# A change to a kernel

A Trainium2 kernel in raw Bass. Each change is traced through the code before it is run; then its result is given, and at the end why.

## The inputs

From the reference program:

~~~python
kernel_name = 'mk_decoder_preln_d1_seqx_r4_7512d7'
~~~

The reference program's inputs, by name, type and shape:

~~~text
x: float32 [1, 2048, 256]
ctx_1024: float32 [1, 1601, 256]
L0_attn_W1_q: float32 [64, 512]
L0_attn_W2_q: float32 [64, 512]
L0_attn_W1_k: float32 [64, 256]
L0_attn_W2_k: float32 [64, 256]
L0_attn_Wv: float32 [256, 256]
L0_attn_bv: float32 [256]
L0_attn_Wo: float32 [256, 256]
L0_attn_bo: float32 [256]
L0_xattn_Wq: float32 [256, 256]
L0_xattn_Wk: float32 [256, 256]
L0_xattn_Wv: float32 [256, 256]
L0_xattn_Wo: float32 [256, 256]
L0_xattn_bo: float32 [256]
L0_ffn_gate_query: float32 [16, 256]
L0_ffn_log_temp: float32 []
L0_ffn_w1: float32 [16, 256, 1024]
L0_ffn_b1: float32 [16, 1024]
L0_ffn_w2: float32 [16, 1024, 256]
L0_ffn_b2: float32 [16, 256]
~~~

## The kernel

This version passes the check below. Parts that the changes do not touch are left out, as marked.

~~~python
from contextlib import ExitStack
import concourse.bass as bass
import numpy as np
from concourse import mybir
F32 = mybir.dt.float32
BF16 = mybir.dt.bfloat16
U32 = mybir.dt.uint32
I32 = mybir.dt.int32
ALU = mybir.AluOpType
ACT = mybir.ActivationFunctionType
AX_X = mybir.AxisListType.X
P = 128
T = 2048
D = 256
DK = D // P
S = 1601
H = 16
DH = D // H
VW = DH + 1
VB = H * VW + (32 - VW)
VP = 288
NC = 6
TB = T // P
TILE = 512
NT = T // TILE
BPT = TILE // P
SB = -(-S // P)
SP = 1604
ST = -(-S // TILE)
E = 16
CAP = 64
FF = 1024
NSLOT = 8
NCH = P // E
CHUNK = T // NCH
NB1 = 5
NONES = 8
NG4 = 4 * NT
KEYS = [(0, 401), (401, 400), (801, 400), (1201, 400)]
EPS = 1e-5
SINK_ITERS = 6
LSCALE = 6.0 ** -0.5
BF16_ONES = float(np.array([0x3F803F80], np.uint32).view(np.float32)[0])
Q_PAIRS = [(0, 1), (0, 2), (0, 3), (1, 2), (1, 3), (2, 3)]
K_PAIRS = [(2, 3), (3, 1), (1, 2), (0, 3), (2, 0), (0, 1)]
Q_SLOTS = (0, 1, 0, 1, 2, 0)
K_SLOTS = (0, 0, 1, 1, 0, 2)
NS = len(Q_SLOTS)
W = dict(start=0.252, hungry=2.38, fed=0.0138, act_near=0.2601, max=2.2344, max_ahead=0.05, max_from=72.59,
         max_end=8.352, prep=0.7203, x=0.8092, lines=0.6125, ctx=1.4858, keys=0.045, early_ctx=0.2835,
         early_lines=9.408, early_x=5.6, ones=0.756, query=0.294, weights=0.003, late=1.5249)
def build_plan():
    quads, first = [], {}
# ... lines 54 to 62 left out
    def load_x(kind, j):
        use = [(b, len(owner) + b - BPT * j) for b in range(BPT * j, BPT * j + BPT)]
        for b, u in use:
            owner.append((kind, b))
            loads_of[kind, b] = u
        return use
    def prep(j):
        use = load_x("prep", j)
        s = [("x_load", "prep", b, u) for b, u in use] + [("stats", "prep", b, u) for b, u in use] + [("carry", j)]
        for n, (b, u) in enumerate(use):
            s += [("norm", "prep", b, u)]
            if n >= 2:
                s += [("project", use[n - 2][0])]
            s += [("x_turn", "prep", b, u)]
        return s + [("project", use[-2][0]), ("project", use[-1][0]), ("carry_out", j)]
# ... lines 78 to 92 left out
    def query(j):
        use = load_x("query", j)
        s = [("x_load", "query", b, u) for b, u in use] + [("stats", "query", b, u) for b, u in use]
        for b, u in use:
            s += [("norm", "query", b, u), ("x_turn", "query", b, u)]
        return s + [("x_query", j, m) for m in range(DK)]
# ... lines 99 to 125 left out
    at = {}
    free = dict.fromkeys(("PE", "DVE", "ACT", "POOL", "SP", "DMA"), 0.0)
    free["shape"] = ""
    LAG, LAND, SWITCH = 0.15, 2.3, 0.11
# ... lines 130 to 133 left out
    def self_share(n):
        kind, j, g, i, _ = quads[n]
        return 1.0 - max(0, i - BPT * j) / BPT if kind == "self" else 1.0
# ... lines 137 to 297 left out
    G_STEPS = ("ctx_k", "ctx_v", "x_turn", "project", "line_turn", "o_turn", "a_turn", "out_proj", "x_query", "max",
# ... lines 299 to 312 left out
        for engine, us, before, event, lag in work(step):
# ... lines 314 to 333 left out
    def weight(name, step):
        if name in ("scores", "pv"):
            return W["hungry"] if free["ACT"] - free["PE"] < W["act_near"] else W["fed"]
        if name == "max":
            want = (done["pv"] - W["max_from"]) / (n_quads - W["max_end"] - W["max_from"])
            return W["max"] if done["max"] < want * len(max_steps) else W["max_ahead"]
        early = ("lines_in", 1, 1) not in at
        if early and name in ("ctx", "lines", "x"):
            return W["early_" + name]
        if name == "x":
            return W["prep"] if ("lines_in", NT - 1, 1) not in at else W["x"]
        return W[name]
# ... lines 346 to 357 left out
        best = None
# ... lines 359 to 394 left out
def decoder_layer(nc, x, ctx_t, w_self, w_o, w_xq, w_xk, w_xv, w_xo, bv, bo, xbo, gate_t, log_temp, w1, b1, w2, b2, out):
    PLAN, QUADS, G_USE = build_plan()
    n_plan = len(PLAN)
    where = {s: n for n, s in enumerate(PLAN)}
    line_d = nc.dram_tensor("line_d", (2, 3, H * NC, T), BF16, kind="Internal").ap()
    xk_d = nc.dram_tensor("xk_d", (3, D, SP), BF16, kind="Internal").ap()
    xq_d = nc.dram_tensor("xq_d", (3, D, T), BF16, kind="Internal").ap()
    shift_d = nc.dram_tensor("shift_d", (NG4, 3, 4, TILE), BF16, kind="Internal").ap()
    x1_d = nc.dram_tensor("x1_d", (T, D), F32, kind="Internal").ap()
    xn_d = nc.dram_tensor("xn_d", (T, D), F32, kind="Internal").ap()
    affin_d = nc.dram_tensor("affin_d", (T, E), F32, kind="Internal").ap()
    ctx = ExitStack()
    with ctx:
        def sb(name, shape, dt=F32):
            return ctx.enter_context(nc.sbuf_tensor(name, shape, dt))
        def sem(name):
            return ctx.enter_context(nc.semaphore(name))
# ... lines 412 to 441 left out
        o_region = sb("o_region", [P, 4 * TILE])
# ... lines 443 to 458 left out
        shift_t = sb("shift_t", [3 * H, TILE], BF16)
# ... lines 460 to 465 left out
        bv_sb = sb("bv_sb", [P, D])
        bo_sb = sb("bo_sb", [P, D])
        xbo_sb = sb("xbo_sb", [P, D])
        ident = sb("ident", [P, P])
# ... lines 470 to 481 left out
        affin = logits
        affin_r = sink.rearrange("p b e -> p (b e)")
        chunk_v = o_region[:, 0:CHUNK]
        best_v = o_region[:, CHUNK:CHUNK + CAP]
        best_i = o_region[:, CHUNK + CAP:CHUNK + 2 * CAP].bitcast(U32)
        best_f = o_region[:, CHUNK + 2 * CAP:CHUNK + 3 * CAP]
        cand_v = o_region[0:E, 512:512 + NCH * CAP]
        cand_i = o_region[0:E, 1024:1024 + NCH * CAP]
        tops = shift_t[0:E, :].bitcast(F32)[:, 0:3 * CAP].rearrange("p (a n) -> p a n", a=3)
        chunk_steps = late_region[:, P + 4 * E:P + 4 * E + NCH]
        chunk_base = late_region[:, P + 4 * E + NCH:P + 4 * E + NCH + 1]
        picked_affin = late_region[:, 256:256 + E // 2 * E].rearrange("p (i e) -> p i e", e=E)
        idx_gather = sb("idx_gather", [P, E // 2], U32)
        idx_scatter = sb("idx_scatter", [P, E // 2], U32)
        h_sb = [even_region[:, 0:1024], self_region[:, 0:1024]]
# ... lines 497 to 507 left out
        row_no = bv_sb[:, 0:P]
# ... lines 509 to 514 left out
        ps = [ctx.enter_context(nc.psum_tensor(f"scores{r}", [P, 2, TILE], F32)) for r in range(2)]
        po = ctx.enter_context(nc.psum_tensor("po", [P, TILE], F32))
        pg = [ctx.enter_context(nc.psum_tensor(f"g{r}", [P, TILE], F32)) for r in range(3)]
        s_w = {n: sem(f"w_{n}") for n in ("ctx", "xk", "xv", "self", "bv", "rest")}
        const_ready = sem("const_ready")
        v_ones = sem("v_ones")
        k_ones = sem("k_ones")
        g_full = sem("g_full")
        g_free = sem("g_free")
# ... lines 524 to 550 left out
        router_pe = sem("router_pe")
        picked = sem("picked")
        affin_stored = sem("affin_stored")
        gates_gathered = [sem(f"gates_gathered{i}") for i in range(E // 2)]
        gathered = [sem(f"gathered{i}") for i in range(E // 2)]
        b1_loaded = [sem(f"b1_loaded{r}") for r in range(NB1)]
        b2_loaded = sem("b2_loaded")
        h_turned = sem("h_turned")
        gelu_done = sem("gelu_done")
        marked = sem("marked")
        pair_sums = sem("pair_sums")
        sums_read = sem("sums_read")
        placed = sem("placed")
        mixed = sem("mixed")
        merged = sem("merged")
        y_ready = sem("y_ready")
# ... lines 567 to 569 left out
        def g_at(step):
            return G_USE[step]
# ... lines 572 to 575 left out
        def count_before(test, step):
            return sum(1 for s in PLAN[:where[step]] if test(s))
# ... lines 578 to 594 left out
        def quad_cols(n):
            kind, j, g, i, _ = QUADS[n]
            off = max(0, i - BPT * j) * P if kind == "self" else 0
            rows = min(P, S - i * P) if kind == "cross" else P
            return off, rows
        ctx_splits = sum(1 for s in splits if s[0] == "ctx_k")
        ctx_parts = [-(-ctx_splits // 2), ctx_splits // 2]
        ctx_users = [g_at(s) for s in PLAN if s[0] in ("ctx_k", "ctx_v")]
        NG = len(G_USE)
        tail = ["col_turn", "col_back"] + [("col_sum", it) for it in range(SINK_ITERS)]
        tail += ["aff", "cand_v", "cand_i", "tops", ("xe", 0), ("xe", 1), ("h", 0, 0), ("h", 0, 1), ("xe", 2),
                 ("h", 1, 0), ("h", 1, 1)]
        for i in range(E // 2):
            if i + 3 < E // 2:
                tail += [("xe", i + 3)]
            if i + 2 < E // 2:
                tail += [("h", i + 2, 0), ("h", i + 2, 1)]
            tail += [("y", i)]
        TG = {s: NG + n for n, s in enumerate(tail)}
        def tail_full(dve, name):
            dve.wait_ge(g_full, TG[name] + 1)
            return pg[TG[name] % 3]
        def tail_bank(pe, name):
            pe.wait_ge(g_free, TG[name] - 2)
            return pg[TG[name] % 3]
        def load_w1(eng, e):
            s = e % NSLOT
            eng.dma_start(slots[s][:, 0:2048].rearrange("p (k n) -> p k n", k=2),
                          w1[e].rearrange("(k p) n -> p k n", p=P)).then_inc(w1_loaded[s], 16)
        def load_w2(eng, e):
            s = e % NSLOT
            eng.dma_start(slots[s][:, 2048:4096].rearrange("p (k n) -> p k n", k=8),
                          w2[e].rearrange("(k p) n -> p k n", p=P)).then_inc(w2_loaded[s], 16)
        def load_line_side(eng, j, side):
            cols = slice(j * TILE, (j + 1) * TILE)
            slots_of, dst = ((Q_SLOTS, q_line[j % 2]), (K_SLOTS, k_line[:, :, cols]))[side]
            for s, part in enumerate(slots_of):
                src = line_d[side, part, :, cols].rearrange("(a e c) t -> c e a t", e=2, c=NC)
                for e in range(2):
                    eng.dma_start(dst[64 * e + s * NC:64 * e + (s + 1) * NC, :, :],
                                  src[:, e, :, :]).then_inc(lines_loaded[j], 16)
        block = ctx.enter_context(nc.Block())
        @block.sync
# ... lines 638 to 766 left out
            def load_b1(i):
                for e in range(2):
                    rows = slice(CAP * e, CAP * (e + 1))
                    sp.dma_start(b1_sb[i % NB1][rows, :], b1[2 * i + e].partition_broadcast(CAP)
                                 ).then_inc(b1_loaded[i % NB1], 16)
# ... lines 772 to 785 left out
            def next_w1(i):
                sp.wait_ge(g_free, TG["h", i, 1] + 1)
                if i + NB1 < E // 2:
                    load_b1(i + NB1)
                for e in range(2 * i + NSLOT, 2 * i + 2 + NSLOT):
                    load_w1(sp, e)
# ... lines 792 to 801 left out
        def _(pool):
# ... lines 803 to 810 left out
            for step in PLAN:
# ... lines 812 to 817 left out
                elif kind == "bias":
# ... lines 819 to 822 left out
                    pool.tensor_tensor(xb[:, u % 4, :], xb[:, u % 4, :], (bo_sb if step[1] == "self" else xbo_sb)[:, :],
                                       ALU.add).then_inc(x_biased, 1)
                elif kind == "ones":
                    if step[1] == 3:
                        pool.wait_ge(g_full, max(ctx_users) + 1)
                        for r in range(2):
                            pool.wait_ge(parts_stored[r], 16 * ctx_parts[r])
# ... lines 830 to 839 left out
                elif kind == "scores" and step[1] in mask_no:
# ... lines 841 to 843 left out
                    pool.wait_ge(exp_done, s + 1)
                    d = probs[:, s % 4, :, off:off + P]
                    pool.affine_select(out=d, in_=d, compare_op=ALU.is_ge, fill=0.0, base=0,
                                       pattern=[[0, 2], [1, P]], channel_multiplier=-1).then_inc(mask_done, 1)
            pool.memset(ones[:, :], 1.0).then_inc(const_ready, 1)
            pool.memset(chunk_steps[:, 0:NCH - 1], float(CHUNK)).then_inc(const_ready, 1)
            pool.memset(chunk_steps[:, NCH - 1:NCH], 1.0).then_inc(const_ready, 1)
            pool.wait_ge(const_ready, 8)
            pool.affine_select(out=chunk_steps[:, 0:NCH - 1], in_=chunk_steps[:, 0:NCH - 1], compare_op=ALU.is_ge,
                               fill=0.0, base=-E, pattern=[[-E, NCH - 1]], channel_multiplier=1
                               ).then_inc(const_ready, 1)
            pool.iota(row_no, pattern=[[1, P]], base=0, channel_multiplier=0,
                      allow_small_or_imprecise_dtypes=True).then_inc(const_ready, 1)
            pool.memset(first_half, 1.0).then_inc(const_ready, 1)
            pool.wait_ge(const_ready, 11)
            pool.affine_select(out=first_half, in_=first_half, compare_op=ALU.is_ge, fill=0.0, base=CAP - 1,
                               pattern=[[0, 1]], channel_multiplier=-1).then_inc(const_ready, 1)
            pool.wait_ge(picked, 2)
            pool.wait_ge(affin_stored, 16)
            for r in range(2):
                pool.wait_ge(xn_stored[r], 16 * TB // 2)
            for r in range(4):
                pool.wait_ge(x_stored[r], 16 * x_stores[r])
            def gather_x(i):
                pool.indirect_dma_start(
                    x_e[i], None, xn_d, bass.IndirectOffsetOnAxis(idx_gather[:, i:i + 1], 0)).then_inc(gathered[i], 16)
            gather_x(0)
            gather_x(1)
# ... lines 872 to 878 left out
            for i in range(E // 2):
# ... lines 880 to 882 left out
                pool.indirect_dma_start(
                    out, bass.IndirectOffsetOnAxis(idx_scatter[:, i:i + 1], 0), y_e[i], None,
                    compute_op=ALU.add).then_inc(scattered, 16)
            pool.wait_ge(scattered, 16 * (E // 2))
        @block.scalar
# ... lines 888 to 924 left out
            def gelu(i):
                act.wait_ge(h_turned, i + 1)
                if i >= 2:
                    act.wait_ge(g_full, TG["y", i - 2] + 1)
                act.activation(h_t[i % 2], ps[i % 2][:, :, :].rearrange("p a b -> p (a b)"),
                               ACT.Gelu_apprx_tanh).then_inc(gelu_done, 1)
            def y_out(i):
                act.wait_ge(merged, i + 1)
                act.copy(y_e[i], po[:, 0:D]).then_inc(y_ready, 1)
# ... lines 934 to 941 left out
        def _(dve):
            steps = [0]
            def link(ins):
                steps[0] += 1
                ins.then_inc(dve_step, 1)
                dve.wait_ge(dve_step, steps[0])
            def full(step):
                dve.wait_ge(g_full, g_at(step) + 1)
                return pg[g_at(step) % 3]
            def rsqrt(y, v, t):
                yi, vi = y.bitcast(I32), v.bitcast(I32)
                link(dve.tensor_scalar(yi, vi, 1, None, ALU.logical_shift_right))
                link(dve.tensor_scalar(yi, yi, -1.0, float(0x5F3759DF), ALU.mult, ALU.add))
                for _ in range(3):
                    link(dve.tensor_tensor(t, y, y, ALU.mult))
                    link(dve.tensor_tensor(t, t, v, ALU.mult))
                    link(dve.tensor_scalar(t, t, -0.5, 1.5, ALU.mult, ALU.add))
                    link(dve.tensor_tensor(y, y, t, ALU.mult))
            def block_stats(u):
                r = u % 4
                if u >= 4 and loads[u - 4][1] != "self":
                    dve.wait_ge(xn_ready, norm_no[u - 4] + 1)
                link(dve.bn_stats(bn[:, r, :], xb[:, r, :]))
                link(dve.bn_aggr(mv[:, r, :], bn[:, r, :]))
                dve.tensor_scalar(mv[:, r, 1:2], mv[:, r, 1:2], EPS, None, ALU.add).then_inc(var_ready, 1)
            def split(src, parts, n, g_count):
                link(dve.tensor_copy(parts[:, 0, 0:n], src))
                dve.tensor_tensor(rest[:, 0:n], src, parts[:, 0, 0:n], ALU.subtract).then_inc(g_free, 1)
                dve.wait_ge(g_free, g_count)
                link(dve.tensor_copy(parts[:, 1, 0:n], rest[:, 0:n]))
                dve.tensor_tensor(parts[:, 2, 0:n], rest[:, 0:n], parts[:, 1, 0:n],
                                  ALU.subtract).then_inc(parts_ready, 1)
            def parts_free(step):
                n = splits.index(step)
                if n >= 2:
                    dve.wait_ge(parts_stored[n % 2], 16 * (n // 2))
                    dve.wait_ge(parts_ready, n)
                return n % 2
# ... lines 980 to 984 left out
            for step in PLAN:
# ... lines 986 to 1114 left out
                elif kind == "shift":
                    k = step[1]
                    if k:
                        dve.wait_ge(g_full, g_at(("shift_turn", k - 1)) + 1)
                    dve.wait_ge(g_free, g_at(("max", k, BPT - 1, 3, ST - 1)) + 1)
                    f0, f1 = shift_f[:, 0, :, :], shift_f[:, 1, :, :]
                    link(dve.reduce_max(f0, mx[:, k % 2, :, :, :], AX_X))
# ... lines 1122 to 1125 left out
                    dve.tensor_tensor(shift_parts[:, :, 2, :], f0, shift_parts[:, :, 1, :],
                                      ALU.subtract).then_inc(shift_split, 1)
                elif kind == "shift_turn":
                    k = step[1]
                    g = full(step)
                    if k:
                        dve.wait_ge(shift_stored, 16 * k)
                    dve.tensor_copy(shift_t[0:12, :], g[0:12, 0:TILE // 2].bitcast(BF16)).then_inc(g_free, 1)
                elif kind == "gate":
                    b = step[1]
                    g = full(step)
                    dve.tensor_copy(logits[:, b, :], g[:, 0:E]).then_inc(g_free, 1)
            def col_view(ap):
                return ap.rearrange("p b e -> p e b")
            def over_experts(v):
                return v.unsqueeze(2).broadcast_to((P, TB, E))
            def over_blocks(v):
                return v.unsqueeze(1).broadcast_to((P, TB, E))
            row, col = tmp16[:, 0, :], tmp16[:, 1, :]
            dve.wait_ge(const_ready, 6)
            dve.wait_ge(temp_ready, 1)
            link(dve.reciprocal(temp[:, 0:1], temp[:, 1:2]))
            dve.wait_ge(g_free, NG)
            link(dve.tensor_scalar(sink[:, :, :], logits[:, :, :], temp[:, 0:1], None, ALU.mult))
            link(dve.reduce_max(row, sink[:, :, :], AX_X))
            dve.tensor_tensor(sink[:, :, :], sink[:, :, :], over_experts(row), ALU.subtract).then_inc(sink_ready, 1)
            dve.wait_ge(sink_act, 1)
            link(dve.reduce_sum(row, affin[:, :, :], AX_X))
            dve.tensor_copy(tmp16[:, 2, :], row).then_inc(sink_ready, 1)
            dve.wait_ge(sink_act, 2)
            link(dve.tensor_tensor(sink[:, :, :], sink[:, :, :], over_experts(tmp16[:, 3, :]), ALU.subtract))
            dve.reduce_max(col, col_view(sink[:, :, :]), AX_X).then_inc(router_pe, 1)
            g = tail_full(dve, "col_turn")
            dve.reduce_max(turned[:, 1, 0:1], g[0:E, 0:P], AX_X).then_inc(g_free, 1)
            dve.wait_ge(g_free, TG["col_turn"] + 1)
            dve.tensor_scalar(turned[:, 0, :], ones[0:E, :], turned[:, 1, 0:1], None, ALU.mult).then_inc(router_pe, 1)
            g = tail_full(dve, "col_back")
            dve.tensor_tensor(sink[:, :, :], sink[:, :, :], over_blocks(g[:, 0:E]), ALU.subtract).then_inc(g_free, 1)
            dve.wait_ge(sink_act, 3)
            for it in range(SINK_ITERS):
                if it:
                    link(dve.reduce_sum(row, affin[:, :, :], AX_X))
                    link(dve.reciprocal(row, row))
                    link(dve.tensor_tensor(affin[:, :, :], affin[:, :, :], over_experts(row), ALU.mult))
                dve.reduce_sum(col, col_view(affin[:, :, :]), AX_X).then_inc(router_pe, 1)
                g = tail_full(dve, ("col_sum", it))
                dve.reciprocal(col, g[:, 0:E]).then_inc(g_free, 1)
                dve.wait_ge(g_free, TG["col_sum", it] + 1)
                last = dve.tensor_tensor(affin[:, :, :], affin[:, :, :], over_blocks(col), ALU.mult)
                if it < SINK_ITERS - 1:
                    link(last)
                else:
                    last.then_inc(router_pe, 1)
            dve.wait_ge(router_pe, 3 + SINK_ITERS)
            dve.tensor_copy(affin_r.rearrange("p (f c e) -> p c f e", f=2, e=E),
                            affin.rearrange("p (c f) e -> p c f e", f=2)).then_inc(router_pe, 1)
            dve.wait_ge(const_ready, 9)
            link(dve.reduce_sum(chunk_base, chunk_steps, AX_X))
            g = tail_full(dve, "aff")
            dve.tensor_copy(chunk_v, g[:, 0:CHUNK]).then_inc(g_free, 1)
            dve.wait_ge(g_free, TG["aff"] + 1)
            for r in range(CAP // 8):
                eight = slice(8 * r, 8 * r + 8)
                link(dve.max(best_v[:, eight], chunk_v))
                link(dve.max_index(best_i[:, eight], best_v[:, eight], chunk_v))
                if r < CAP // 8 - 1:
                    link(dve.match_replace(out=chunk_v, in_to_replace=best_v[:, eight], in_values=chunk_v,
                                           imm_value=-1.0))
            dve.tensor_scalar(best_f, best_i, chunk_base, None, ALU.add).then_inc(router_pe, 1)
            for name, cand in (("cand_v", cand_v), ("cand_i", cand_i)):
                g = tail_full(dve, name)
                dve.tensor_copy(cand, g[0:E, :]).then_inc(g_free, 1)
            dve.wait_ge(g_free, TG["cand_i"] + 1)
            for r in range(CAP // 8):
                vals = tops[:, 0, 8 * r:8 * r + 8]
                link(dve.max(vals, cand_v))
                link(dve.match_replace(out=cand_v, in_to_replace=vals, in_values=cand_v, imm_value=-1.0))
            link(dve.scalar_tensor_tensor(out=cand_i, in0=cand_v, scalar=-1.0, in1=cand_i, op0=ALU.is_equal,
                                          op1=ALU.mult))
            for r in range(CAP // 8):
                vals = tops[:, 1, 8 * r:8 * r + 8]
                link(dve.max(vals, cand_i))
                if r < CAP // 8 - 1:
                    link(dve.match_replace(out=cand_i, in_to_replace=vals, in_values=cand_i, imm_value=0.0))
            dve.tensor_scalar(tops[:, 2, :], tops[:, 1, :], -1.0, None, ALU.add).then_inc(router_pe, 1)
            g = tail_full(dve, "tops")
            by_pair = g[0:CAP, 0:E].rearrange("p (i e) -> p e i", e=2)
            for e in range(2):
                dve.tensor_copy(idx_gather[CAP * e:CAP * (e + 1), :], by_pair[:, e, :]).then_inc(picked, 1)
            link(dve.tensor_copy(idx_f[0:CAP, :], by_pair[:, 0, :]))
            dve.tensor_copy(idx_f[CAP:P, :], by_pair[:, 1, :]).then_inc(g_free, 1)
            dve.wait_ge(g_free, TG["tops"] + 1)
            dve.wait_ge(const_ready, 12)
            def mark(i):
                if i >= 2:
                    dve.wait_ge(pair_sums, i - 1)
                link(dve.tensor_scalar(marks[i % 2][:, 0:P], ident[:, :], idx_f[:, i:i + 1], None, ALU.mult))
                dve.tensor_scalar(marks[i % 2][:, P:2 * P], row_no, idx_f[:, i:i + 1], None,
                                  ALU.is_equal).then_inc(marked, 1)
            def read_sums(q):
                four = slice(4 * q, 4 * q + 4)
                dve.wait_ge(pair_sums, 4 * q + 4)
                sums = ps[q][:, :, :].rearrange("p a b -> p (a b)").rearrange("p (i n) -> p i n", i=4)
                link(dve.tensor_tensor(mix[:, four, 0:CAP], sums[:, :, 0:CAP],
                                       idx_f[:, four].unsqueeze(2).broadcast_to((P, 4, CAP)), ALU.is_equal))
                dve.scalar_tensor_tensor(out=unused[:, four, :], in0=sums[:, :, P:2 * P], scalar=0.0,
                                         in1=row_no.unsqueeze(1).broadcast_to((P, 4, P)), op0=ALU.is_equal,
                                         op1=ALU.mult).then_inc(sums_read, 1)
            def place_rows():
                dve.wait_ge(sums_read, 2)
                link(dve.reduce_sum(again, mix[:, :, 0:CAP], AX_X))
                link(dve.reduce_max(spare, unused, AX_X))
                link(dve.tensor_scalar(again, again, first_half, None, ALU.subtract))
                link(dve.tensor_scalar(keep, again, -1.0, 1.0, ALU.mult, ALU.add))
                link(dve.tensor_tensor(mix[:, :, CAP:P], ident[:, CAP:P].unsqueeze(1).broadcast_to((P, E // 2, CAP)),
                                       keep.unsqueeze(2).broadcast_to((P, E // 2, CAP)), ALU.mult))
                link(dve.tensor_tensor(spare, spare, idx_f, ALU.subtract))
                link(dve.tensor_tensor(spare, spare, again, ALU.mult))
                dve.tensor_tensor(idx_scatter[:, :], idx_f, spare, ALU.add).then_inc(placed, 1)
            def expert_in(i):
                g = tail_full(dve, ("xe", i))
                dve.tensor_copy(x_et[i % 2], g[:, 0:DK * P].rearrange("p (k n) -> p k n", k=DK)).then_inc(g_free, 1)
            def hidden(i):
                dve.wait_ge(b1_loaded[i % NB1], 32 * (i // NB1 + 1))
                if i >= 2:
                    dve.wait_ge(h_turned, i - 1)
                for f in range(2):
                    g = tail_full(dve, ("h", i, f))
                    dve.tensor_tensor(h_sb[i % 2][:, f * TILE:(f + 1) * TILE], g[:, :],
                                      b1_sb[i % NB1][:, f * TILE:(f + 1) * TILE], ALU.add).then_inc(g_free, 1)
            def expert_out(i):
                dve.wait_ge(gates_gathered[i], 16)
                for e in range(2):
                    rows = slice(CAP * e, CAP * (e + 1))
                    last = dve.tensor_scalar(mix[rows, i, :], mix[rows, i, :],
                                             picked_affin[rows, i, 2 * i + e:2 * i + e + 1], None, ALU.mult)
                last.then_inc(mixed, 1)
                g = tail_full(dve, ("y", i))
                if i == 0:
                    dve.wait_ge(b2_loaded, 96)
                if i >= 2:
                    dve.wait_ge(merged, i - 1)
                dve.tensor_tensor(y_sum[i % 2], g[:, 0:D], b2_sb[i], ALU.add).then_inc(g_free, 1)
            for i in range(E // 2):
                mark(i)
            expert_in(0)
            expert_in(1)
            read_sums(0)
            read_sums(1)
            hidden(0)
            expert_in(2)
            place_rows()
            hidden(1)
            for i in range(E // 2):
                if i + 3 < E // 2:
                    expert_in(i + 3)
                if i + 2 < E // 2:
                    hidden(i + 2)
                expert_out(i)
        @block.tensor
        def _(pe):
            def bank(step):
                n = g_at(step)
                if n >= 3:
                    pe.wait_ge(g_free, n - 2)
                return pg[n % 3]
            def after(step):
                pe.wait_ge(g_free, g_at(step) + 1)
# ... lines 1294 to 1343 left out
            for step in PLAN:
# ... lines 1345 to 1432 left out
                elif kind == "gate":
# ... lines 1434 to 1436 left out
                    for k in range(DK):
                        mm = pe.matmul(g[:, 0:E], xn_t[:, k, c:c + P], gate_sb[:, k, :],
                                       start=(k == 0), stop=(k == DK - 1))
                mm.then_inc(g_full, 1)
            g = tail_bank(pe, "col_turn")
            pe.wait_ge(router_pe, 1)
            pe.transpose(g[0:E, 0:P], tmp16[:, 1, :], ident[:, :]).then_inc(g_full, 1)
            g = tail_bank(pe, "col_back")
            pe.wait_ge(router_pe, 2)
            pe.matmul(g[:, 0:E], turned[:, 0, :], ident[0:E, 0:E], start=True, stop=True).then_inc(g_full, 1)
            pe.wait_ge(const_ready, 6)
            for it in range(SINK_ITERS):
                g = tail_bank(pe, ("col_sum", it))
                pe.wait_ge(router_pe, 3 + it)
                pe.matmul(g[:, 0:E], ones[:, :], tmp16[:, 1, :], start=True, stop=True).then_inc(g_full, 1)
            g = tail_bank(pe, "aff")
            pe.wait_ge(router_pe, 4 + SINK_ITERS)
            pe.transpose(g[:, 0:P], affin_r[:, 0:P], ident[:, :])
            pe.transpose(g[:, P:2 * P], affin_r[:, P:2 * P], ident[:, :]).then_inc(g_full, 1)
            pe.wait_ge(router_pe, 5 + SINK_ITERS)
            for name, best in (("cand_v", best_v), ("cand_i", best_f)):
                g = tail_bank(pe, name)
                for c in range(NCH):
                    mm = pe.matmul(g[0:E, c * CAP:(c + 1) * CAP], ident[:, c * E:(c + 1) * E], best,
                                   start=True, stop=True)
                mm.then_inc(g_full, 1)
            g = tail_bank(pe, "tops")
            pe.wait_ge(router_pe, 6 + SINK_ITERS)
            pe.transpose(g[0:CAP, 0:E], tops[:, 2, :], ident[0:E, 0:E]).then_inc(g_full, 1)
            def expert_in(i):
                g = tail_bank(pe, ("xe", i))
                pe.wait_ge(gathered[i], 16)
                for k in range(DK):
                    mm = pe.transpose(g[:, k * P:(k + 1) * P], x_e[i][:, k * P:(k + 1) * P], ident[:, :])
                mm.then_inc(g_full, 1)
            def hidden(i):
                for e in range(2):
                    n = 2 * i + e
                    pe.wait_ge(w1_loaded[n % NSLOT], 16 * (n // NSLOT + 1))
                pe.wait_ge(g_free, TG["xe", i] + 1)
                for f in range(2):
                    g = tail_bank(pe, ("h", i, f))
                    for k in range(DK):
                        for e in range(2):
                            w = slots[(2 * i + e) % NSLOT][:, 0:2048].rearrange("p (k n) -> p k n", k=DK)
                            mm = pe.matmul(g[CAP * e:CAP * (e + 1), :], x_et[i % 2][:, k, CAP * e:CAP * (e + 1)],
                                           w[:, k, f * TILE:(f + 1) * TILE], start=(k == 0), stop=(k == DK - 1))
                    mm.then_inc(g_full, 1)
            def turn_hidden(i):
                pe.wait_ge(g_free, TG["h", i, 1] + 1)
                if i >= 2:
                    pe.wait_ge(gelu_done, i - 1)
                else:
                    pe.wait_ge(sums_read, i + 1)
                pt = ps[i % 2][:, :, :].rearrange("p a b -> p (a b)")
                for f in range(8):
                    mm = pe.transpose(pt[:, f * P:(f + 1) * P], h_sb[i % 2][:, f * P:(f + 1) * P], ident[:, :])
                mm.then_inc(h_turned, 1)
            def expert_out(i):
                g = tail_bank(pe, ("y", i))
                pe.wait_ge(gelu_done, i + 1)
                for n in range(2 * i, 2 * i + 2):
                    pe.wait_ge(w2_loaded[n % NSLOT], 16 * (n // NSLOT + 1))
                for f in range(8):
                    for e in range(2):
                        w = slots[(2 * i + e) % NSLOT][:, 2048:4096].rearrange("p (k n) -> p k n", k=8)
                        mm = pe.matmul(g[CAP * e:CAP * (e + 1), 0:D],
                                       h_t[i % 2][:, f * P + CAP * e:f * P + CAP * (e + 1)], w[:, f, :],
                                       start=(f == 0), stop=(f == 7))
                mm.then_inc(g_full, 1)
            def pair_sum(i):
                pe.wait_ge(marked, i + 1)
                pe.matmul(ps[i // 4][:, i % 4 // 2, i % 2 * 2 * P:(i % 2 + 1) * 2 * P], ones[:, :], marks[i % 2],
                          start=True, stop=True).then_inc(pair_sums, 1)
            def merge(i):
                pe.wait_ge(mixed, i + 1)
                pe.wait_ge(g_free, TG["y", i] + 1)
                if i == 0:
                    pe.wait_ge(placed, 1)
                    pe.wait_ge(o_free, len(evacs))
                else:
                    pe.wait_ge(y_ready, i)
                pe.matmul(po[:, 0:D], mix[:, i, :], y_sum[i % 2], start=True, stop=True).then_inc(merged, 1)
            pe.wait_ge(exp_done, 2 * len(QUADS))
            for i in range(E // 2):
                pair_sum(i)
            expert_in(0)
            expert_in(1)
            hidden(0)
            expert_in(2)
            hidden(1)
            turn_hidden(0)
            for i in range(E // 2):
                if i + 1 < E // 2:
                    turn_hidden(i + 1)
                if i:
                    merge(i - 1)
# ... lines 1534 to 1539 left out
def kernel(**inputs):
# ... lines 1541 to 1543 left out
    def turned(name):
        return np.ascontiguousarray(np.asarray(inputs[name]).T)
    def array(name):
        return np.ascontiguousarray(np.asarray(inputs[name]))
# ... lines 1548 to 1569 left out
    args = [nc.dram_tensor(f"in_{n}", a.shape, mybir.dt.from_np(a.dtype), kind="ExternalInput").ap()
            for n, a in layout.items()]
    out = nc.dram_tensor("out", (T, D), F32, kind="ExternalOutput").ap()
# ... lines 1573 to 1576 left out
~~~

## The check

Each version is built for the chip and then run in the instruction-level simulator with its race detector on. The run must end, and the outputs must be finite and agree with the reference within bounds. A version can fail by a data race, a semaphore race, a deadlock, NaN or inf, wrong values, a read of memory that it has not written, or a refusal by the build. The simulator fills memory that was never written with NaN and refuses most reads of bytes that still belong to an earlier tile. The race detector takes semaphore waits and drains, with what follows from them, as order. Queue order serves between TensorE's matmuls and transposes, except in the row-tile case below; on another engine it does not order a compute instruction's write after an earlier compute instruction's read, whatever the distance. It also counts as data races, when nothing orders them, two engines on one PSUM bank and 32-partition quadrant, reads included; two matmuls from different row tiles of one tiling mode into one bank and quadrant; and two Pool instructions in which different Q7 cores both read or both write the same 16 partitions, the cores being counted from each operand's start partition. A wait on an engine's compute instruction covers its earlier compute instructions. Most reads of SBUF or PSUM bytes last written under another tensor's name are refused, padding included.

## Change 1, to the kernel above

~~~diff
--- before.py
+++ after.py
@@ -485,9 +485,24 @@
         best_v = o_region[:, CHUNK:CHUNK + CAP]
         best_i = o_region[:, CHUNK + CAP:CHUNK + 2 * CAP].bitcast(U32)
         best_f = o_region[:, CHUNK + 2 * CAP:CHUNK + 3 * CAP]
-        cand_v = o_region[0:E, 512:512 + NCH * CAP]
-        cand_i = o_region[0:E, 1024:1024 + NCH * CAP]
-        tops = shift_t[0:E, :].bitcast(F32)[:, 0:3 * CAP].rearrange("p (a n) -> p a n", a=3)
+        cand_v = o_region[0:E, 512:512 + NCH // 2 * CAP]
+        tops = o_region[0:E, 768:768 + CAP]
+        best_t = o_region[0:CAP, 832:832 + P]
+        over = o_region[:, 960:960 + 2 * CAP].rearrange("p (a n) -> p a n", a=2)
+        shifted = [o_region[:, 1088 + 2 * CAP * r:1088 + 2 * CAP * (r + 1)] for r in range(2)]
+        kept = o_region[:, 1344:1344 + CAP]
+        limit = o_region[:, 1408:1416]
+        counts = o_region[:, 1416:1418]
+        sums = o_region[:, 1418:1422]
+        need, taken, offset, left, n_here = (o_region[:, 1422 + r:1423 + r] for r in range(5))
+        offset_i = o_region[:, 1428:1429].bitcast(I32)
+        bit_i = o_region[:, 1430:1436].bitcast(I32)
+        bits = o_region[:, 1436:1442]
+        others = o_region[:, 1442:1448]
+        bit_no = o_region[:, 1448:1454].bitcast(I32)
+        same_expert = bo_sb[:, 0:P]
+        chunks_before = bo_sb[:, P:2 * P]
+        mirror = bv_sb[0:CAP, 168:168 + CAP]
         chunk_steps = late_region[:, P + 4 * E:P + 4 * E + NCH]
         chunk_base = late_region[:, P + 4 * E + NCH:P + 4 * E + NCH + 1]
         picked_affin = late_region[:, 256:256 + E // 2 * E].rearrange("p (i e) -> p i e", e=E)
@@ -557,6 +572,7 @@
         b2_loaded = sem("b2_loaded")
         h_turned = sem("h_turned")
         gelu_done = sem("gelu_done")
+        same_ready = sem("same_ready")
         marked = sem("marked")
         pair_sums = sem("pair_sums")
         sums_read = sem("sums_read")
@@ -602,7 +618,7 @@
         ctx_users = [g_at(s) for s in PLAN if s[0] in ("ctx_k", "ctx_v")]
         NG = len(G_USE)
         tail = ["col_turn", "col_back"] + [("col_sum", it) for it in range(SINK_ITERS)]
-        tail += ["aff", "cand_v", "cand_i", "tops", ("xe", 0), ("xe", 1), ("h", 0, 0), ("h", 0, 1), ("xe", 2),
+        tail += ["aff", "best_t", "cand_a", "cand_b", "limit", "sums", "tops", ("xe", 0), ("xe", 1), ("h", 0, 0), ("h", 0, 1), ("xe", 2),
                  ("h", 1, 0), ("h", 1, 1)]
         for i in range(E // 2):
             if i + 3 < E // 2:
@@ -847,7 +863,7 @@
                                        pattern=[[0, 2], [1, P]], channel_multiplier=-1).then_inc(mask_done, 1)
             pool.memset(ones[:, :], 1.0).then_inc(const_ready, 1)
             pool.memset(chunk_steps[:, 0:NCH - 1], float(CHUNK)).then_inc(const_ready, 1)
-            pool.memset(chunk_steps[:, NCH - 1:NCH], 1.0).then_inc(const_ready, 1)
+            pool.memset(chunk_steps[:, NCH - 1:NCH], 0.0).then_inc(const_ready, 1)
             pool.wait_ge(const_ready, 8)
             pool.affine_select(out=chunk_steps[:, 0:NCH - 1], in_=chunk_steps[:, 0:NCH - 1], compare_op=ALU.is_ge,
                                fill=0.0, base=-E, pattern=[[-E, NCH - 1]], channel_multiplier=1
@@ -858,6 +874,16 @@
             pool.wait_ge(const_ready, 11)
             pool.affine_select(out=first_half, in_=first_half, compare_op=ALU.is_ge, fill=0.0, base=CAP - 1,
                                pattern=[[0, 1]], channel_multiplier=-1).then_inc(const_ready, 1)
+            pool.wait_ge(const_ready, 12)
+            pool.memset(mirror, 0.0).then_inc(const_ready, 1)
+            pool.wait_ge(const_ready, 13)
+            pool.affine_select(out=mirror, in_=mirror, compare_op=ALU.not_equal, fill=1.0, base=1 - CAP,
+                               pattern=[[1, CAP]], channel_multiplier=1).then_inc(const_ready, 1)
+            pool.wait_ge(const_ready, 14)
+            pool.iota(bit_no, pattern=[[1, 6]], base=0, channel_multiplier=0).then_inc(const_ready, 1)
+            pool.wait_ge(same_ready, 1)
+            pool.affine_select(out=chunks_before, in_=same_expert, compare_op=ALU.is_gt, fill=0.0, base=0,
+                               pattern=[[1, P]], channel_multiplier=-1).then_inc(const_ready, 1)
             pool.wait_ge(picked, 2)
             pool.wait_ge(affin_stored, 16)
             for r in range(2):
@@ -1152,6 +1178,9 @@
             dve.wait_ge(sink_act, 1)
             link(dve.reduce_sum(row, affin[:, :, :], AX_X))
             dve.tensor_copy(tmp16[:, 2, :], row).then_inc(sink_ready, 1)
+            link(dve.reduce_sum(col, ident[:, :].rearrange("p (c e) -> p e c", e=E), AX_X))
+            dve.tensor_copy(same_expert.rearrange("p (c e) -> p c e", e=E),
+                            col.unsqueeze(1).broadcast_to((P, NCH, E))).then_inc(same_ready, 1)
             dve.wait_ge(sink_act, 2)
             link(dve.tensor_tensor(sink[:, :, :], sink[:, :, :], over_experts(tmp16[:, 3, :]), ALU.subtract))
             dve.reduce_max(col, col_view(sink[:, :, :]), AX_X).then_inc(router_pe, 1)
@@ -1192,22 +1221,55 @@
                     link(dve.match_replace(out=chunk_v, in_to_replace=best_v[:, eight], in_values=chunk_v,
                                            imm_value=-1.0))
             dve.tensor_scalar(best_f, best_i, chunk_base, None, ALU.add).then_inc(router_pe, 1)
-            for name, cand in (("cand_v", cand_v), ("cand_i", cand_i)):
-                g = tail_full(dve, name)
-                dve.tensor_copy(cand, g[0:E, :]).then_inc(g_free, 1)
-            dve.wait_ge(g_free, TG["cand_i"] + 1)
+            g = tail_full(dve, "best_t")
+            dve.tensor_copy(best_t, g[0:CAP, 0:P]).then_inc(g_free, 1)
+            g = tail_full(dve, "cand_a")
+            dve.tensor_copy(cand_v, g[0:E, 0:NCH // 2 * CAP]).then_inc(g_free, 1)
+            dve.wait_ge(g_free, TG["cand_a"] + 1)
+            g = tail_full(dve, "cand_b")
+            dve.tensor_tensor(cand_v, g[0:E, 0:NCH // 2 * CAP], cand_v, ALU.max).then_inc(g_free, 1)
+            dve.wait_ge(g_free, TG["cand_b"] + 1)
             for r in range(CAP // 8):
-                vals = tops[:, 0, 8 * r:8 * r + 8]
-                link(dve.max(vals, cand_v))
-                link(dve.match_replace(out=cand_v, in_to_replace=vals, in_values=cand_v, imm_value=-1.0))
-            link(dve.scalar_tensor_tensor(out=cand_i, in0=cand_v, scalar=-1.0, in1=cand_i, op0=ALU.is_equal,
-                                          op1=ALU.mult))
-            for r in range(CAP // 8):
-                vals = tops[:, 1, 8 * r:8 * r + 8]
-                link(dve.max(vals, cand_i))
+                vals = tops[:, 8 * r:8 * r + 8]
                 if r < CAP // 8 - 1:
-                    link(dve.match_replace(out=cand_i, in_to_replace=vals, in_values=cand_i, imm_value=0.0))
-            dve.tensor_scalar(tops[:, 2, :], tops[:, 1, :], -1.0, None, ALU.add).then_inc(router_pe, 1)
+                    link(dve.max(vals, cand_v))
+                    link(dve.match_replace(out=cand_v, in_to_replace=vals, in_values=cand_v, imm_value=-1.0))
+                else:
+                    dve.max(vals, cand_v).then_inc(router_pe, 1)
+            g = tail_full(dve, "limit")
+            dve.tensor_copy(limit, g[:, 0:8]).then_inc(g_free, 1)
+            dve.wait_ge(g_free, TG["limit"] + 1)
+            link(dve.tensor_scalar(over[:, 0, :], best_v, limit[:, 7:8], None, ALU.is_gt))
+            link(dve.tensor_scalar(over[:, 1, :], best_v, limit[:, 7:8], None, ALU.is_ge))
+            dve.reduce_sum(counts, over, AX_X).then_inc(router_pe, 1)
+            for r in range(2):
+                link(dve.memset(shifted[r][:, 0:CAP], 0.0))
+            g = tail_full(dve, "sums")
+            dve.tensor_copy(sums, g[:, 0:4]).then_inc(g_free, 1)
+            dve.wait_ge(g_free, TG["sums"] + 1)
+            link(dve.tensor_scalar(need, sums[:, 0:1], -1.0, float(CAP), ALU.mult, ALU.add))
+            link(dve.scalar_tensor_tensor(out=taken, in0=sums[:, 3:4], scalar=sums[:, 2:3], in1=need,
+                                          op0=ALU.subtract, op1=ALU.min))
+            link(dve.tensor_tensor(offset, sums[:, 2:3], taken, ALU.add))
+            link(dve.tensor_tensor(left, need, taken, ALU.subtract))
+            link(dve.scalar_tensor_tensor(out=n_here, in0=left, scalar=counts[:, 0:1], in1=counts[:, 1:2],
+                                          op0=ALU.add, op1=ALU.min))
+            link(dve.scalar_tensor_tensor(out=shifted[0][:, CAP:2 * CAP], in0=row_no[:, 0:CAP], scalar=n_here,
+                                          in1=best_f, op0=ALU.is_lt, op1=ALU.mult))
+            link(dve.tensor_copy(offset_i, offset))
+            link(dve.tensor_tensor(bit_i, offset_i.broadcast_to((P, 6)), bit_no, ALU.logical_shift_right))
+            link(dve.tensor_scalar(bit_i, bit_i, 1, None, ALU.bitwise_and))
+            link(dve.tensor_copy(bits, bit_i))
+            link(dve.tensor_scalar(others, bits, -1.0, 1.0, ALU.mult, ALU.add))
+            for k in range(6):
+                src, dst = shifted[k % 2], shifted[1 - k % 2]
+                link(dve.tensor_scalar(kept, src[:, CAP:2 * CAP], others[:, k:k + 1], None, ALU.mult))
+                last = dve.scalar_tensor_tensor(out=dst[:, CAP:2 * CAP], in0=src[:, CAP - (1 << k):2 * CAP - (1 << k)],
+                                                scalar=bits[:, k:k + 1], in1=kept, op0=ALU.mult, op1=ALU.add)
+                if k < 5:
+                    link(last)
+                else:
+                    last.then_inc(router_pe, 1)
             g = tail_full(dve, "tops")
             by_pair = g[0:CAP, 0:E].rearrange("p (i e) -> p e i", e=2)
             for e in range(2):
@@ -1215,7 +1277,7 @@
             link(dve.tensor_copy(idx_f[0:CAP, :], by_pair[:, 0, :]))
             dve.tensor_copy(idx_f[CAP:P, :], by_pair[:, 1, :]).then_inc(g_free, 1)
             dve.wait_ge(g_free, TG["tops"] + 1)
-            dve.wait_ge(const_ready, 12)
+            dve.wait_ge(const_ready, 15)
             def mark(i):
                 if i >= 2:
                     dve.wait_ge(pair_sums, i - 1)
@@ -1266,16 +1328,20 @@
                 if i >= 2:
                     dve.wait_ge(merged, i - 1)
                 dve.tensor_tensor(y_sum[i % 2], g[:, 0:D], b2_sb[i], ALU.add).then_inc(g_free, 1)
-            for i in range(E // 2):
+            for i in range(4):
                 mark(i)
             expert_in(0)
             expert_in(1)
+            mark(4)
+            mark(5)
             read_sums(0)
+            hidden(0)
+            mark(6)
+            mark(7)
+            expert_in(2)
             read_sums(1)
-            hidden(0)
-            expert_in(2)
+            hidden(1)
             place_rows()
-            hidden(1)
             for i in range(E // 2):
                 if i + 3 < E // 2:
                     expert_in(i + 3)
@@ -1453,16 +1519,33 @@
             pe.wait_ge(router_pe, 4 + SINK_ITERS)
             pe.transpose(g[:, 0:P], affin_r[:, 0:P], ident[:, :])
             pe.transpose(g[:, P:2 * P], affin_r[:, P:2 * P], ident[:, :]).then_inc(g_full, 1)
+            g = tail_bank(pe, "best_t")
             pe.wait_ge(router_pe, 5 + SINK_ITERS)
-            for name, best in (("cand_v", best_v), ("cand_i", best_f)):
-                g = tail_bank(pe, name)
-                for c in range(NCH):
-                    mm = pe.matmul(g[0:E, c * CAP:(c + 1) * CAP], ident[:, c * E:(c + 1) * E], best,
-                                   start=True, stop=True)
-                mm.then_inc(g_full, 1)
+            pe.transpose(g[0:CAP, 0:P], best_v, ident[:, :]).then_inc(g_full, 1)
+            g = tail_bank(pe, "cand_a")
+            for c in range(0, NCH, 2):
+                mm = pe.matmul(g[0:E, c // 2 * CAP:(c // 2 + 1) * CAP], ident[:, c * E:(c + 1) * E], best_v,
+                               start=True, stop=True)
+            mm.then_inc(g_full, 1)
+            g = tail_bank(pe, "cand_b")
+            pe.wait_ge(const_ready, 14)
+            pe.wait_ge(g_free, TG["best_t"] + 1)
+            for c in range(1, NCH, 2):
+                mm = pe.matmul(g[0:E, c // 2 * CAP:(c // 2 + 1) * CAP], best_t[:, c * E:(c + 1) * E], mirror,
+                               start=True, stop=True)
+            mm.then_inc(g_full, 1)
+            g = tail_bank(pe, "limit")
+            pe.wait_ge(same_ready, 1)
+            pe.wait_ge(router_pe, 6 + SINK_ITERS)
+            pe.matmul(g[:, 0:8], same_expert[0:E, :], tops[:, CAP - 8:CAP], start=True, stop=True).then_inc(g_full, 1)
+            g = tail_bank(pe, "sums")
+            pe.wait_ge(const_ready, 16)
+            pe.wait_ge(router_pe, 7 + SINK_ITERS)
+            pe.matmul(g[:, 0:2], same_expert, counts, start=True, stop=True)
+            pe.matmul(g[:, 2:4], chunks_before, counts, start=True, stop=True).then_inc(g_full, 1)
             g = tail_bank(pe, "tops")
-            pe.wait_ge(router_pe, 6 + SINK_ITERS)
-            pe.transpose(g[0:CAP, 0:E], tops[:, 2, :], ident[0:E, 0:E]).then_inc(g_full, 1)
+            pe.wait_ge(router_pe, 8 + SINK_ITERS)
+            pe.matmul(g[0:CAP, 0:E], shifted[0][:, CAP:2 * CAP], same_expert[:, 0:E], start=True, stop=True).then_inc(g_full, 1)
             def expert_in(i):
                 g = tail_bank(pe, ("xe", i))
                 pe.wait_ge(gathered[i], 16)
@@ -1518,12 +1601,16 @@
                     pe.wait_ge(y_ready, i)
                 pe.matmul(po[:, 0:D], mix[:, i, :], y_sum[i % 2], start=True, stop=True).then_inc(merged, 1)
             pe.wait_ge(exp_done, 2 * len(QUADS))
-            for i in range(E // 2):
+            for i in range(4):
                 pair_sum(i)
             expert_in(0)
             expert_in(1)
             hidden(0)
+            pair_sum(4)
+            pair_sum(5)
             expert_in(2)
+            pair_sum(6)
+            pair_sum(7)
             hidden(1)
             turn_hidden(0)
             for i in range(E // 2):
~~~

### Trace

1. Hunks in order.
 - Views: `cand_v` becomes 256 wide. `tops`, `best_t`, `over`, `shifted`, `kept`, `limit`, `counts`, `sums`, five [P,1] columns, `bit_i`, `bits`, `others` and `bit_no` lie in `o_region` 768:1454. `same_expert` and `chunks_before` lie in `bo_sb`, `mirror` in `bv_sb[0:64,168:232]`.
 - `same_ready` is new, and the tail list gains banks.
 - Pool: the last chunk step becomes 0.0; `mirror`, `bit_no` and `chunks_before` follow, `const_ready` 13 to 16.
 - DVE: `same_expert`, then the new selection, then the wait on 15 and reordered marks, sums and `place_rows`.
 - PE: new matmuls, and `pair_sum` split 4, 2, 2.

2. Do the `o_region` views overlap? best_f 384:448, cand_v 512:768, tops 768:832, best_t 832:960, over 960:1088, shifted 1088:1344, kept 1344:1408, limit 1408:1416, counts 1416:1418, sums 1418:1422, columns 1422:1427, offset_i 1428, bit_i 1430:1436, bits to 1442, others to 1448, bit_no to 1454. They are disjoint within 2048 columns.

3. `const_ready` count. Pool waits for 8 after `ones` and two chunk_steps memsets, so 5 came earlier and `ones` gives 6. Then 9 affine, 10 iota, 11 memset, 12 affine, 13 and 14 mirror, 15 `bit_no`, 16 `chunks_before`. PE waits 14 for `mirror` and 16 before `sums`. DVE reads `bit_no` after `tail_full(dve, "sums")`, whose PE producer waited for 16, so that read follows the iota.

4. `router_pe`: 1, 2, then 3 to 8 for column sums, 9 last affin, 10 affin_r, 11 best_f, 12 last `dve.max`, 13 `counts`, 14 last shift. PE waits 4+6, 5+6, 6+6, 7+6, 8+6. These agree.

5. Banks. DVE frees aff, best_t, cand_a, cand_b, limit, sums, tops, one increment each, in the tail's order. For `cand_b`, TG-2 asks for best_t's bank, and the explicit `TG["best_t"] + 1` asks for the same count. In `sums`, two `start=True` matmuls share one bank. The Trainium skill's PSUM page states that first_mm clears bits and not data, so columns 0:2 survive the second.

6. Is `same_expert` safe in `bo_sb`? Pool's bias steps read `bo_sb`, and all precede the `ones` memset. `dve.wait_ge(const_ready, 6)` waits for that memset, which covers them. `col` is reused by `reduce_max(col, ...)`, but the `link` on the sink subtraction stands between, and its wait covers the earlier copy. Pool's own write of `chunks_before` follows its wait on 14 and `same_ready`.

7. Values. `ident` summed over c gives col[p,e]=1 where p%16==e. `mirror` is 1 where k+n=63. `cand_b` thus holds odd chunks reversed, and the maximum of a descending and an ascending list keeps the best 64 of each pair. Seven replacements then an eighth `max` make `limit[:,7:8]` the 64th value. A chunk's prefix is m>p in `chunks_before`. need = 64 - total above; taken = min(ties before, need); n_here = min(left + above, at least).

8. Shifting: k=0 reads columns 63:127 of shifted[0] into 64:128 of shifted[1]; k=3 reads 56:120 of shifted[1] into shifted[0]; k=5 reads 32:96 of shifted[1] into shifted[0]. Columns 0:64 are zeroed in both. Could offset be 64, outside six bits? Then prefix plus taken fills everything, n_here is 0 and zeros shift. The final `tops` matmul sums one nonzero token per slot, and chunk_base no longer carries the +1 that was subtracted before. Numbers hold.

9. Operands: int32 shift and `bitwise_and` are both on int32 views; the `cand_b` maximum takes one PSUM input. Every SBUF pair starts at partition 0.

10. Reordered marks. mark(4) waits pair_sums 3, and PE has run pair_sum 0 to 3. mark(6) waits 5, given by pair_sum(4) after PE's hidden(0). mark(7) waits 6. PE's expert_in(2) precedes pair_sum(6), and DVE marks 6 before expert_in(2); nothing waits in a ring. turn_hidden(0) waits sums_read 1 and turn_hidden(1) waits 2, so ps[0] and ps[1] are drained first.

11. Does moving `place_rows()` after `hidden(1)` hurt? `hidden(1)` writes h_sb[1], `self_region[:, 0:1024]`. Where `unused`, `marks` and `mix` lie is in lines left out. An alias with h_sb[1] or h_t[1] would now lose data, but no printed line shows one.

12. Who else owns the bytes of `bit_no` at the time of its write? `pool.iota(bit_no, ...)` stands after `pool.wait_ge(const_ready, 14)` and before `pool.wait_ge(same_ready, 1)`. Every count up to 14 is Pool's own tail or earlier constants; none is raised by DVE, ACT or PE at the end of attention. `o_region` is [P, 4*TILE], the size of four head groups of `po` [P, TILE], and PE has `o_turn` steps. Columns 1448:1454 would be in the third group.

13. Can Pool reach the iota before the last tile's group is evacuated and turned? Its printed PLAN steps are bias, ones and mask. A mask waits only on a self quad's `exp_done`. The wait lines of bias are left out; its visible operands are `xb` and a bias row, neither of which depends on attention output. Cross quads of the last tile have no Pool step. Nothing printed orders Pool after the last write or read of `o_region`. Earlier, every view of the selection in `o_region` was first written by DVE after `g_free` NG, so this hazard did not exist.

14. Consequence: Pool's write would be unordered with the evacuation of `po` into the same columns and with PE's later reads there. The evacuation could also erase the bit numbers. `mirror` at the same place sits in `bv_sb`, where `row_no` was already written at this time, so it differs.

15. Weighing. Selection arithmetic, counts and banks hold. The outstanding fault is the early `bit_no` iota in `o_region`, placed ahead of the wait that would have ordered it. The use of `o_region` during the plan and the wait of bias are partly unseen, so a pass remains possible. The moved `place_rows` adds a second doubt of the same kind. The forecast is a data race.

Verdict before the run: it fails with a data race (chance of passing: 33 in 100).

### Result

The version passed the check. It also gave the right result on a Trainium2 chip.

## Why change 1 passed

A near version was refused by the build:

~~~text
AssertionError: tensor_tensor: in0 and in1 cannot both be in PSUM; an instruction reads at most one non-scalar input from PSUM (copy one to SBUF first)
  line 1655, in kernel: decoder_layer(nc, *args, out)
  line 967, in decoder_layer: @block.vector
  line 1228, in _: dve.tensor_tensor(cand_v.rearrange("p (c n) -> p c n", n=CAP), lists[:, :, 0, :], lists[:, :, 1, :],
~~~

From that version to this one (the hunks that bear on the fault; one other is left out):

~~~diff
--- before.py
+++ after.py
@@ -619,5 +619,5 @@
         NG = len(G_USE)
         tail = ["col_turn", "col_back"] + [("col_sum", it) for it in range(SINK_ITERS)]
-        tail += ["aff", "best_t", "cand_v", "limit", "sums", "tops", ("xe", 0), ("xe", 1), ("h", 0, 0), ("h", 0, 1), ("xe", 2),
+        tail += ["aff", "best_t", "cand_a", "cand_b", "limit", "sums", "tops", ("xe", 0), ("xe", 1), ("h", 0, 0), ("h", 0, 1), ("xe", 2),
                  ("h", 1, 0), ("h", 1, 1)]
         for i in range(E // 2):
@@ -1224,9 +1224,10 @@
             g = tail_full(dve, "best_t")
             dve.tensor_copy(best_t, g[0:CAP, 0:P]).then_inc(g_free, 1)
-            g = tail_full(dve, "cand_v")
-            lists = g[0:E, :].rearrange("p (c r n) -> p c r n", r=2, n=CAP)
-            dve.tensor_tensor(cand_v.rearrange("p (c n) -> p c n", n=CAP), lists[:, :, 0, :], lists[:, :, 1, :],
-                              ALU.max).then_inc(g_free, 1)
-            dve.wait_ge(g_free, TG["cand_v"] + 1)
+            g = tail_full(dve, "cand_a")
+            dve.tensor_copy(cand_v, g[0:E, 0:NCH // 2 * CAP]).then_inc(g_free, 1)
+            dve.wait_ge(g_free, TG["cand_a"] + 1)
+            g = tail_full(dve, "cand_b")
+            dve.tensor_tensor(cand_v, g[0:E, 0:NCH // 2 * CAP], cand_v, ALU.max).then_inc(g_free, 1)
+            dve.wait_ge(g_free, TG["cand_b"] + 1)
             for r in range(CAP // 8):
                 vals = tops[:, 8 * r:8 * r + 8]
@@ -1522,11 +1523,15 @@
             pe.wait_ge(router_pe, 5 + SINK_ITERS)
             pe.transpose(g[0:CAP, 0:P], best_v, ident[:, :]).then_inc(g_full, 1)
-            g = tail_bank(pe, "cand_v")
+            g = tail_bank(pe, "cand_a")
             for c in range(0, NCH, 2):
-                pe.matmul(g[0:E, c * CAP:(c + 1) * CAP], ident[:, c * E:(c + 1) * E], best_v, start=True, stop=True)
+                mm = pe.matmul(g[0:E, c // 2 * CAP:(c // 2 + 1) * CAP], ident[:, c * E:(c + 1) * E], best_v,
+                               start=True, stop=True)
+            mm.then_inc(g_full, 1)
+            g = tail_bank(pe, "cand_b")
             pe.wait_ge(const_ready, 14)
             pe.wait_ge(g_free, TG["best_t"] + 1)
             for c in range(1, NCH, 2):
-                mm = pe.matmul(g[0:E, c * CAP:(c + 1) * CAP], best_t[:, c * E:(c + 1) * E], mirror, start=True, stop=True)
+                mm = pe.matmul(g[0:E, c // 2 * CAP:(c // 2 + 1) * CAP], best_t[:, c * E:(c + 1) * E], mirror,
+                               start=True, stop=True)
             mm.then_inc(g_full, 1)
             g = tail_bank(pe, "limit")
~~~

The place where this could most easily have broken is the merge of the even and odd chunk lists.

The near version took `lists[:, :, 0, :]` and `lists[:, :, 1, :]` as the two inputs of one `dve.tensor_tensor`. Both are views of the PSUM bank `g`. The message names that instruction and states the rule: at most one non-scalar input from PSUM. The Trainium skill's PSUM page agrees, and adds that the chip reads a second PSUM input as zeros without an error, so the refusal stands for a real fault. The near version on a chip is not run.

Here the lists go to two banks. `dve.tensor_copy(cand_v, g[0:E, 0:NCH // 2 * CAP])` moves the first list to SBUF, and `dve.wait_ge(g_free, TG["cand_a"] + 1)` orders that write before the read. `dve.tensor_tensor(cand_v, g[0:E, 0:NCH // 2 * CAP], cand_v, ALU.max)` then has one PSUM input.

PE increments `g_full` once for each of the two names and DVE increments `g_free` once, so the tail's numbering holds. `pe.wait_ge(g_free, TG["best_t"] + 1)` orders the SBUF copy of `best_t` before the odd chunks' matmuls read it. The chip run gave the right result.

The trace in hindsight. Steps 12 to 15 went wrong. They took `o_region` to be four groups of `po`, still in use at `pool.iota(bit_no, ...)`, and turned "nothing printed orders Pool" into a race. The printed lines show neither that use of columns 1448 to 1454 nor its timing; they only leave the question open. The passing run reported no such race.

Step 12 also said who raises the first five `const_ready` counts, which is not printed. Step 13 said that no bias operand depends on attention output, although the lines that load and wait for `xb` are not printed. It also said that a mask waits only on `exp_done`, although lines 841 to 843, just before that wait, are left out.

Step 5 is false on a count. `tail_bank(pe, "cand_b")` waits for `TG["cand_b"] - 2`, which is `TG["best_t"]`: it frees the bank of `aff`. The explicit wait asks for one more, and it is the one that protects `best_t`.

Step 9 had the deciding rule right, in half a line. The second doubt, in step 11, brought no reported failure in the passing version.

To carry over. When a VectorE instruction merges two matmul results, check that at most one tensor input is in PSUM, and that the copy of the other to SBUF is waited for. A buffer's unseen earlier use is an open question, and not evidence of a race.
